# A change to a kernel

A Trainium2 kernel in raw Bass. Each change is traced through the code before it is run; then its result is given, and at the end why.

## The inputs

The reference program's inputs, by name, type and shape:

~~~text
x: float32 [2, 256, 512]
ctx_1024: float32 [2, 512, 128]
mask_SxS2_ff0: float32 [256, 512]
L0_attn_q_weight: float32 [512, 512]
L0_attn_q_scale: float32 [512]
L0_attn_k_weight: float32 [128, 512]
L0_attn_k_scale: float32 [128]
L0_attn_v_weight: float32 [128, 512]
L0_attn_v_scale: float32 [128]
L0_attn_o_weight: float32 [512, 512]
L0_attn_o_scale: float32 [512]
L0_ffn_qweight: int32 [8, 512, 16]
L0_ffn_lut4: float32 [512, 16]
L0_ffn_lut8: float32 [512, 256]
L0_ffn_bias: float32 [512]
~~~

## The kernel

This version passes the check below. Parts that the changes do not touch are left out, as marked.

~~~python
import math
from contextlib import ExitStack
import concourse.bass as bass
from concourse import mybir
F32 = mybir.dt.float32
BF16 = mybir.dt.bfloat16
I32 = mybir.dt.int32
U8 = mybir.dt.uint8
ALU = mybir.AluOpType
ACT = mybir.ActivationFunctionType
AX = mybir.AxisListType
P = 128
B, S, D = 2, 256, 512
T2 = 512
H, G, HD = 32, 8, 16
R = H // G
N = B * S
NT = N // P
DT = D // P
QT = S // P
KV = G * HD
VW = 32
Q_PART = (0, 0, 1, 1, 0, 2)
K_PART = (0, 1, 0, 1, 2, 0)
SLOTS = len(Q_PART)
KR = SLOTS * HD
MX_PARTS = 3
KRM = KR + MX_PARTS
MX_ROWS = MX_PARTS * R
HT = P // HD
EPS = 1e-5
LOWEST = -3.4e38
HUGE = 1e6
SAFE = 1e30
LUT = 16
PLANES = 4
EARLY = 2
LEAVES = 6
BITS = 32
WORDS = D // BITS
UNITS = 2 * B * G
SM_RING = 3
MX_RING = 4
L1 = B * G
X1_KEPT = {L1 + 9: 2, L1 + 10: 3}
ROWS_AHEAD = 2
SCORES_AHEAD = 3
SCORES_FIRST = 2
PT_RING = 3
T_RING = 2
A_RING = 3
Q_SENDS = ((0, 0, 1), (0, 1, 2), (0, 2, 4), (1, 0, 2), (1, 2, 4))
Q_FIRST = 3
SPREAD = (((0, 1, 2, 7, 8, 9), (3, 4, 5, 10, 11, 12)),
          ((1, 2, 3, 15, 17, 19), (7, 8, 9, 21, 23, 25)))
STEPS = (4, 3)
MORE_STEPS = ((G + 1, (0, 5, 6, 6, 6, 3, 0, 0, 0, 0)),
              (2 * G + 1, (0, 0, 0, 9, 0, 0, 0, 0)),
              (3 * G + 1, (0, 0, 0, 0, 0, 0, 0, 0)))
LAG = {"norm_x2": 0, "project_a": 0, "project_o": 0, "ffn": 0, "turn_x1": 0, "second_x1": 0, "third_x1": 0, "turn_o": 0, "turn_x2": 0, "turn_w": 0}
X1_PARTS = ("turn_x1", "second_x1", "third_x1")
Q_STEPS = 13
FIRST_LEAF = 7
POOL_LEAVES = 2 * (L1 - FIRST_LEAF)
CLAMP = 2.0 ** 125
WARM = (28, 28)
def layer(u):
    return u // (B * G)
def batch(u):
    return u // G % B
def group(u):
    return u % G
def key_tiles(u):
    return (T2 if layer(u) else S) // P
def first_chunk(u):
    return sum(key_tiles(v) for v in range(u))
def fills(u):
    return R * QT if layer(u) else R
def row_block(u, i):
    return i % R * QT + i // R
def first_fill(u):
    return sum(fills(v) for v in range(u))
def head_rows(g):
    return slice(g * R % HT, g * R % HT + R)
def upcoming(u):
    if u == 0:
        return [(v, i) for v in range(SCORES_FIRST, SCORES_AHEAD + 1) for i in range(fills(v))]
    if u + SCORES_AHEAD < L1:
        return [(u + SCORES_AHEAD, i) for i in range(fills(u + SCORES_AHEAD))]
    if L1 <= u + 2 < UNITS:
        return [(u + 2, i) for i in range(fills(u + 2))]
    return []
def root_scales():
    scales_ = [1.0]
    for _ in range(3):
        scales_.append(-math.copysign((abs(scales_[-1]) / 2) ** (1 / 3), scales_[-1]))
    return scales_[:0:-1]
ROOT_SCALES = root_scales()
ROOT_GUESS = 0x5EF9DFC0 - (1 << 31)
def table_plan():
    steps, fills_, free_at, merges = [], [], [(i, 0) for i in range(LEAVES)], 0
    for o in range(DT):
        held = []
        for n in range(LUT // 2):
            place, after = (-1, 0) if n == 0 else free_at.pop(0)
            fills_.append((o, n, place, after))
            steps.append(("leaf", o, n, place))
            held.append((0, place))
            while len(held) > 1 and held[-1][0] == held[-2][0]:
                level, source = held.pop()
                into = held.pop()[1]
                merges += 1
                steps.append(("merge", o, level + 1, into, source))
                free_at.append((source, merges))
                held.append((level + 1, into))
    return steps, fills_
def table_pace():
    steps, leaves = table_plan()
    merges = [n for n, step in enumerate(steps) if step[0] == "merge"]
    slots = [(u, k) for u in range(FIRST_LEAF, L1) for k in (0, 1)] + [(u, k) for u in range(L1, UNITS) for k in (0, 2)[:1 + (u < L1 + 5)]]
    slots = slots[:len(leaves)]
    fill_pace = {first_chunk(u) + k: 1 for u, k in slots if u >= L1}
    clamp_pace = {}
    for u, k in slots:
        at = (u + 2, R * QT - 1 if k else R * QT - 3)
        clamp_pace[at] = clamp_pace.get(at, 0) + 1
    pace, done, began = {}, -Q_STEPS, {}
    for u in range(UNITS):
        for k in range(key_tiles(u)):
            c = first_chunk(u) + k
            busy = u in (G + 1, G + 2, G + 3) and k == 0 or layer(u) and k == 3
            pace[c] = 0
            if busy or done == len(merges):
                continue
            if done >= 0:
                whole = sum(step[0] == "leaf" for step in steps[:merges[done]])
                at, half = slots[whole - 1]
                if (u, k) < (at + 1, 0) if not half else (u, k) < (at + 1, 1):
                    continue
                began[done + 1] = c
            pace[c] = 1
            done += 1
    assert done == len(merges)
    for (u, k), (_, _, _, freed) in zip(slots, leaves):
        assert not freed or began[freed] < first_chunk(u) + k
    return pace, fill_pace, clamp_pace
def kernel_body(nc, x_tok, x_T, wq_T, wkv_T, wo_T, scales_in, v_scale, o_scale,
                ctx, ctx_T, mask, qweight, lut4, bias, out):
    SIDE = {c: [] for c in range(2 * first_chunk(UNITS) + 2)}
    def side_at(c, what, t, half=1):
        SIDE[2 * c + half].append((what, t))
    for b in range(B):
        for n, t in enumerate(range(b * QT, (b + 1) * QT)):
            at = 2 * first_chunk(G * (b + 1) + 1)
            for slot, what in zip(SPREAD[b][n], ("turn_o", "project_a", "project_o") + X1_PARTS):
                side_at((at + slot) // 2, what, t, slot % 2)
            at = first_chunk(B * G + G * (b + 1) + 1) if b < B - 1 else first_chunk(UNITS)
            late = b < B - 1
            side_at(at, "norm_x2", t)
            side_at(at + (5 + 2 * n) * late, "turn_x2", t)
            side_at(at + (16 + 2 * n) * late, "ffn", t)
    LAST = 2 * first_chunk(UNITS) + 1
    SIDE[LAST].sort(key=lambda s: ("norm_x2", "turn_x2", "ffn").index(s[0]))
    for o in range(DT):
        side_at(first_chunk(3 * G + 4) + o, "turn_w", o)
    EXTRA = {first_chunk(first) + n: count for first, counts in MORE_STEPS for n, count in enumerate(counts)}
    STEPS_LOW, FILLS_LOW = table_plan()
    PACE, FILL_PACE, CLAMP_PACE = table_pace()
    order = [s for c in sorted(SIDE) for s in SIDE[c] if s[0] not in ("norm_x2", "project_a")]
    PS_USE = {what: n for n, what in enumerate(order)}
    with ExitStack() as stack:
        def sb(name, shape, dt=F32):
            return stack.enter_context(nc.sbuf_tensor(name, shape, dt))
        def sem(name):
            return stack.enter_context(nc.semaphore(name))
        ident = sb("ident", [P, P])
        ones = sb("ones", [P, P])
        xT = sb("xT", [P, DT, N])
        wqT = sb("wqT", [P, DT, D])
        wkvT = sb("wkvT", [P, DT, 2 * KV])
        woT = sb("woT", [P, DT, D])
        x = sb("x", [P, NT, D])
        O = sb("O", [P, NT, D])
        QA = sb("QA", [P, B, HT, DT, S], BF16)
        KA1 = sb("KA1", [P, G, N], BF16)
        KA2 = sb("KA2", [P, G, B * T2], BF16)
        V1 = sb("V1", [P, NT, G, VW])
        V2 = sb("V2", [P, B * T2 // P, G, VW])
        SM = sb("SM", [P, SM_RING, R * QT, T2])
        PTs = sb("PTs", [P, PT_RING, R * S])
        maskq = sb("maskq", [P, QT, T2])
        mx = sb("mx", [P, MX_RING, R * QT])
        mx_left = sb("mx_left", [P, R * QT])
# ... lines 194 to 218 left out
        root = sb("root", [P, 3, QT])
        def free(slot, start, size):
            return SM[:, slot].rearrange("p a t -> p (a t)")[:, start:start + size]
        wq_raw = free(0, 0, DT * D).rearrange("p (i o) -> p i o", i=DT)
        wkv_raw = free(0, DT * D, DT * 2 * KV).rearrange("p (i o) -> p i o", i=DT)
        abs_q = free(0, DT * (D + 2 * KV), D)
        abs_kv = free(0, DT * (D + 2 * KV) + D, 2 * KV)
        wo_raw = free(1, 0, DT * D).rearrange("p (i o) -> p i o", i=DT)
        cT = free(1, DT * D, B * T2)
        cN = free(1, DT * D + B * T2, B * T2)
        qf = (free(2, 0, DT * S).rearrange("p (o n) -> p o n", o=DT), SM[:, 2, DT:2 * DT, S:T2])
        kf = free(2, 2 * T2, N)
        abs_o = SM[:, 2, DT + 1:DT + 1 + D // S, 0:S]
        sv = free(2, 3 * T2, KV)
        identb = free(2, 3 * T2 + KV, P // 2).bitcast(BF16)
        mxb = free(2, 3 * T2 + KV + P // 2, QT * P).bitcast(BF16).rearrange("p (a q n) -> p a q n", a=2, q=QT)
        so = tmp[:]
        B_COL = 8
        q_parts = [flat[:, 0:3 * DT * S].rearrange("p (s o n) -> p s o n", s=3, o=DT)
                   for flat in (O[:].rearrange("p t d -> p (t d)").bitcast(BF16), x[:].rearrange("p t d -> p (t d)").bitcast(BF16))]
        k_parts = V2[:].rearrange("p a g v -> p (a g v)").bitcast(BF16)[:, 0:3 * N].rearrange("p (s n) -> p s n", s=3)
        c_parts = free(0, 0, DT * D).bitcast(BF16)[:, 0:3 * B * T2].rearrange("p (s n) -> p s n", s=3)
        bit = masks[:].rearrange("p o c w b -> p o c (w b)").bitcast(U8).rearrange("p o c (w b k) -> p o c w k b", w=WORDS, k=4)
        OT = wkvT[:, 0, :]
        x2T = wkvT[:, 1:3, :].rearrange("p a (b n) -> p (a b) n", n=P)
        w_low = xT
        def place(n, o):
            return w_low[:, o] if n < 0 else wqT[:, n] if n < DT else leaf[:, n - DT]
        def x1_part(what, t):
            return parts[:, X1_PARTS.index(what), :, t % QT * P:(t % QT + 1) * P]
        def by_dim(row):
            return row.rearrange("p (o d h) -> p o h d", o=DT, d=HD)
        def inputs(row):
            return row.rearrange("p (w k b) -> p w k b", w=WORDS, k=4)
        w_lowT = wqT
        PT = stack.enter_context(nc.psum_tensor("PT", [P, T_RING, 512], F32))
        PA = stack.enter_context(nc.psum_tensor("PA", [P, A_RING, 512], F32))
        PO = stack.enter_context(nc.psum_tensor("PO", [P, 512], F32))
        maxima_rows = [PO[VW * j:VW * j + MX_PARTS, S:2 * S].bitcast(BF16).rearrange("p (r n) -> p r n", r=2) for j in range(2)]
        PM = stack.enter_context(nc.psum_tensor("PM", [P, 512], F32))
        PS = stack.enter_context(nc.psum_tensor("PS", [P, 512], F32))
        def q_psum(b, o):
            bank = PS[:] if (b, o // 2) == (1, 0) else PT[:, 0 if b else o // 2, :]
            return bank[:, (o % 2) * S:(o % 2 + 1) * S]
        LAST_BANKS = {("turn_x2", NT - 1): PA[:, 0], ("ffn", NT - 2): PA[:, 1], ("ffn", NT - 1): PT[:, 0]}
        def ps_bank(what, t):
            return LAST_BANKS.get((what, t), PS[:])
# ... lines 266 to 294 left out
        q_split = sem("q_split")
        c_split = sem("c_split")
        v2_ready = sem("v2_ready")
        mx_split = sem("mx_split")
        rows_full = sem("rows_full")
        rows_out = sem("rows_out")
        qa_ready = [sem(f"qa_ready{n}") for n in range(len(Q_SENDS))]
        ka1_ready = sem("ka1_ready")
        ka2_ready = sem("ka2_ready")
# ... lines 304 to 313 left out
        ps_free = sem("ps_free")
        x1_ready = sem("x1_ready")
        x1_kept = sem("x1_kept")
        x2_ready = sem("x2_ready")
        qa2_first = [sem(f"qa2_first{b}") for b in range(B)]
# ... lines 319 to 322 left out
        def dma_tile(eng, dst, src, s):
            eng.dma_start(dst, src).then_inc(s, 16)
        @block.sync
        def _(sp):
            dma_tile(sp, wkv_raw, wkv_T.rearrange("(t p) n -> p t n", p=P), ld_wkv)
            dma_tile(sp, xT[:], x_T.rearrange("(t p) n -> p t n", p=P), ld_x)
            dma_tile(sp, wq_raw, wq_T.rearrange("(t p) n -> p t n", p=P), ld_wq)
            dma_tile(sp, cT, ctx_T, ld_ctx)
            dma_tile(sp, cN.rearrange("p (t d) -> p t d", d=KV), ctx.rearrange("(t p) d -> p t d", p=P), ld_ctx)
            dma_tile(sp, wo_raw, wo_T.rearrange("(t p) n -> p t n", p=P), ld_wo)
            dma_tile(sp, lut[:], lut4, ld_lut)
            dma_tile(sp, biasb[:], bias.rearrange("(a o) -> a o", a=1).broadcast_to([P, D]), ld_lut)
            def send_k(ka, source, ready):
                for s in range(SLOTS):
                    dma_tile(sp, ka[s * HD:(s + 1) * HD, :, :], source[:, K_PART[s]], ready)
            def send_q(n):
                b, o0, o1 = Q_SENDS[n]
                sp.wait_ge(q_split, 2 + n)
                for s in range(SLOTS):
                    dma_tile(sp, QA[s * HD:(s + 1) * HD, b, :, o0:o1, :], q_parts[b][:, Q_PART[s], o0:o1, :], qa_ready[n])
            sp.wait_ge(q_split, 1)
            send_k(KA1, k_parts, ka1_ready)
            for n in range(len(Q_SENDS)):
                send_q(n)
            sp.wait_ge(qa_ready[-1], 16 * SLOTS)
            dma_tile(sp, x[:], x_tok.rearrange("(t p) d -> p t d", p=P), ld_xn)
            sp.wait_ge(c_split, 1)
            send_k(KA2, c_parts, ka2_ready)
            sp.wait_ge(scales, 4)
            dma_tile(sp, maskq[:], mask.rearrange("(t p) k -> p t k", p=P), ld_mask)
            def rows_of_x1(b, o0, o1, ready):
                for s in range(SLOTS):
                    dma_tile(sp, QA[s * HD:(s + 1) * HD, b, :, o0:o1, :], parts[:, Q_PART[s], o0:o1, :], ready)
            for b in range(B):
                sp.wait_ge(ps_free, PS_USE[(X1_PARTS[-1], QT * (b + 1) - 1)] + 1)
                sp.wait_ge(a_full, first_fill(G * (b + 1)))
                sp.wait_ge(t_full, 2 * first_chunk(G * (b + 1)))
                rows_of_x1(b, 0, EARLY * R * HD // P, qa2_first[b])
                rows_of_x1(b, EARLY * R * HD // P, DT, qa2_rest[b])
            for t in range(NT):
                sp.wait_ge(y_ready, t + 1)
                dma_tile(sp, out[t * P:(t + 1) * P, :], O[:, t, :], y_sent)
            sp.wait_ge(y_sent, 16 * NT)
        @block.gpsimd
        def _(pool):
            own = [0]
            def link(ins):
                own[0] += 1
                ins.then_inc(pool_own, 1)
                pool.wait_ge(pool_own, own[0])
            nc.gpsimd.memset(ones[:], 1.0)
            link(nc.gpsimd.memset(ident[:], 0.0))
            nc.gpsimd.affine_select(out=ident[:], in_=ident[:], compare_op=ALU.not_equal, fill=1.0, base=0,
                                    pattern=[[-1, P]], channel_multiplier=1).then_inc(const_ready, 1)
            link(nc.gpsimd.memset(V1[:], 0.0))
            nc.gpsimd.memset(V1[:, :, :, HD:HD + 1], 1.0).then_inc(const_ready, 1)
            pool.wait_ge(const_ready, 2)
            nc.gpsimd.memset(KA1[KR:KRM], -1.0).then_inc(const_ready, 1)
            pool.wait_ge(const_ready, 3)
            link(nc.gpsimd.memset(mxb, 0.0))
            nc.gpsimd.tensor_copy(identb, ident[:]).then_inc(const_ready, 1)
            nc.gpsimd.tensor_scalar(minus[:], ident[:], -(HD ** 0.5), None, ALU.mult).then_inc(const_ready, 1)
            def split_maxima(u):
                pool.wait_ge(sm_ready, first_fill(u + 1))
                if u >= 2:
                    pool.wait_ge(rows_full, u - 1)
                split_ = [mxb[:, u % 2, :, s * R:(s + 1) * R].rearrange("p q r -> p r q") for s in range(MX_PARTS)]
                whole = mx[:, u % MX_RING, :].rearrange("p (r q) -> p r q", q=QT)
                left = mx_left[:].rearrange("p (r q) -> p r q", q=QT)
                link(nc.gpsimd.tensor_copy(split_[0], whole))
                link(nc.gpsimd.tensor_tensor(left, whole, split_[0], ALU.subtract))
                link(nc.gpsimd.tensor_copy(split_[1], left))
                nc.gpsimd.tensor_tensor(split_[2], left, split_[1], ALU.subtract).then_inc(mx_split, 1)
            def split_context():
                pool.wait_ge(signs, 4)
                link(nc.gpsimd.tensor_tensor(wo_raw[:, 0:2], wo_raw[:, 0:2], wo_raw[:, 2:4], ALU.add))
                yield
                nc.gpsimd.tensor_tensor(abs_o, wo_raw[:, 0].rearrange("p (a o) -> p a o", o=S),
                                        wo_raw[:, 1].rearrange("p (a o) -> p a o", o=S), ALU.add).then_inc(wo_sums, 1)
                yield
                pool.wait_ge(ld_ctx, 32)
                pool.wait_ge(abs_ready, 2)
                pool.wait_ge(signs, 2)
                link(nc.gpsimd.tensor_copy(c_parts[:, 0], cT))
                yield
                link(nc.gpsimd.tensor_tensor(cT, cT, c_parts[:, 0], ALU.subtract))
                yield
                link(nc.gpsimd.tensor_copy(c_parts[:, 1], cT))
                yield
                nc.gpsimd.tensor_tensor(c_parts[:, 2], cT, c_parts[:, 1], ALU.subtract).then_inc(c_split, 1)
                yield
                pool.wait_ge(ka1_ready, 16 * SLOTS)
                link(nc.gpsimd.memset(V2[:], 0.0))
                yield
                link(nc.gpsimd.memset(V2[:, :, :, HD:HD + 1], 1.0))
                nc.gpsimd.tensor_copy(V2[:, :, :, 0:HD], cN.rearrange("p (t g d) -> p t g d", g=G, d=HD)).then_inc(v2_ready, 1)
                yield
                pool.wait_ge(signs, 3)
                pool.wait_ge(scales, 4)
                for i in range(DT):
                    nc.gpsimd.tensor_tensor(woT[:, i, :], woT[:, i, :], so, ALU.mult).then_inc(wo_scaled, 1)
                    yield
            def clamp(o, n, where, merges_before):
                row = place(where, o)
                clamped[0] += 1
                if clamped[0] > POOL_LEAVES:
                    pool.wait_ge(leaf_signed, clamped[0] - POOL_LEAVES)
                else:
                    if clamped[0] == 1:
                        pool.wait_ge(clamps, 1)
                        pool.wait_ge(masks_ready, 1)
                        pool.wait_ge(q_ready, 2 + B * DT)
                    if merges_before:
                        pool.wait_ge(merged, merges_before)
                    link(nc.gpsimd.tensor_scalar(inputs(row), bit[:, o, 0], clamp_scale[:, o, n:n + 1], clamp_bias[:, o, n:n + 1],
                                                 ALU.mult, ALU.add))
                nc.gpsimd.tensor_scalar(row, row, clamp_high[:, o, n:n + 1], clamp_low[:, o, n:n + 1],
                                        ALU.min, ALU.max).then_inc(leaf_ready, 1)
            clamped = [0]
            leaves_left = iter(FILLS_LOW)
            def shift(u):
                for i in range(R * QT):
                    pool.wait_ge(sm_ready, first_fill(u) + i + 1)
                    n = row_block(u, i)
                    row = SM[:, u % SM_RING, n, :]
                    nc.gpsimd.tensor_scalar(row, row, -1.0, mx[:, u % MX_RING, n:n + 1], ALU.mult, ALU.add).then_inc(sub_done, 1)
                    for _ in range(CLAMP_PACE.get((u, i), 0)):
                        clamp(*next(leaves_left))
            between = split_context()
            for u in range(L1):
                split_maxima(u)
                for i in range(R * QT):
                    for _ in range(CLAMP_PACE.get((u, i), 0)):
                        clamp(*next(leaves_left))
                for _ in range(2 * (1 <= u <= 4 or 7 <= u <= 8)):
                    next(between, None)
            for _ in between:
                pass
            def keep_x1(t):
                pool.wait_ge(x1_ready, t + 1)
                nc.gpsimd.tensor_copy(x[:, t].rearrange("p (o h d) -> p o h d", o=DT, d=HD), by_dim(O[:, t])).then_inc(x1_kept, 1)
            for t in range(QT):
                keep_x1(t)
            for u in range(L1, UNITS):
                shift(u)
                if u in X1_KEPT:
                    keep_x1(X1_KEPT[u])
        @block.scalar
        def _(act):
            own = [0]
            def link(ins):
                own[0] += 1
                ins.then_inc(act_own, 1)
                act.wait_ge(act_own, own[0])
            dma_tile(act, planes[:], qweight[:, :, 0:PLANES, :], ld_planes)
            dma_tile(act, scl[:], scales_in, ld_scales)
            dma_tile(act, vo_scales[:, 0:KV], v_scale.rearrange("(a o) -> a o", a=1).broadcast_to([P, KV]), ld_scales)
            dma_tile(act, vo_scales[:, KV:KV + D], o_scale.rearrange("(a o) -> a o", a=1).broadcast_to([P, D]), ld_scales)
            act.wait_ge(ld_wkv, 16)
            nc.scalar.activation(wkvT[:], wkv_raw, ACT.Sign).then_inc(signs, 1)
            act.wait_ge(ld_wq, 16)
            nc.scalar.activation(wqT[:], wq_raw, ACT.Sign).then_inc(signs, 1)
            act.wait_ge(scales, 1)
            act.wait_ge(q_ready, 1)
            nc.scalar.activation(kf, PA[:, 0, :], ACT.Copy, scale=wsum[:, 4:5]).then_inc(q_out, 1)
            act.wait_ge(scales, 2)
            for b in range(B):
                if b == 1:
                    act.wait_ge(ld_wo, 16)
                    link(nc.scalar.activation(woT[:], wo_raw, ACT.Sign))
                    nc.scalar.activation(wo_raw, wo_raw, ACT.Abs).then_inc(signs, 2)
                for o in range(DT):
                    act.wait_ge(q_ready, 2 + b * (DT + 1) + (o | 1))
                    nc.scalar.activation(qf[b][:, o], q_psum(b, o), ACT.Copy,
                                         scale=wsum[:, o:o + 1]).then_inc(q_out, 1)
            def exps(u, k):
                c = first_chunk(u) + k
                if c >= PT_RING:
                    act.wait_ge(pv_done, c - PT_RING + 1)
                for j in range(2):
                    act.wait_ge(t_full, 2 * c + j + 1)
                    nc.scalar.activation(PTs[:, c % PT_RING, j * 512:(j + 1) * 512], PT[:, (2 * c + j) % T_RING, :],
                                         ACT.Exp, scale=-1.0 if layer(u) else 1.0).then_inc(exp_done, 1)
                    if j == 0:
                        for what, t in SIDE[2 * c]:
                            side(what, t)
            def rows(u):
                act.wait_ge(rows_full, u + 1)
                b, g = batch(u), group(u)
                heads = head_rows(g)
                for j in range(2):
                    nc.scalar.activation(QA[KR:KRM, b, heads.start + 2 * j:heads.start + 2 * j + 2, g * R // HT, :], maxima_rows[j],
                                         ACT.Copy).then_inc(rows_out, 1)
            def unload(u):
                act.wait_ge(pv_done, first_chunk(u + 1))
                if u >= 1:
                    act.wait_ge(pm_full, u)
                nc.scalar.activation(OT, PO[:, 0:S], ACT.Copy).then_inc(po_free, 1)
            def side(what, t):
                if what not in ("turn_o", "turn_x2", "turn_w") + X1_PARTS:
                    return
                act.wait_ge(ps_full, PS_USE[(what, t)] + 1)
                turned = ps_bank(what, t).rearrange("p (o n) -> p o n", o=DT)
                if what in ("turn_o", "turn_x2"):
                    nc.scalar.activation(oT2[t % 2], turned, ACT.Copy).then_inc(ps_free, 1)
                if what in X1_PARTS:
                    if what == "turn_x1" and t >= QT:
                        act.wait_ge(qa2_first[t // QT - 1], 16 * SLOTS)
                        act.wait_ge(qa2_rest[t // QT - 1], 16 * SLOTS)
                    nc.scalar.activation(x1_part(what, t), turned, ACT.Copy, scale=HD ** -0.5).then_inc(ps_free, 1)
                if what == "turn_w":
                    nc.scalar.activation(w_lowT[:, :, t * P:(t + 1) * P], turned, ACT.Copy).then_inc(ps_free, 1)
            def fill(o, n, where, merges_before):
                if merges_before:
                    act.wait_ge(merged, merges_before)
                nc.scalar.activation(inputs(place(where, o)), bit[:, o, 0], ACT.Identity, scale=clamp_scale[:, o, n:n + 1],
                                     bias=clamp_bias[:, o, n:n + 1]).then_inc(leaf_signed, 1)
            oT2 = (oT[:], x2T)
            fills_left = iter(FILLS_LOW[POOL_LEAVES:])
            rows(0)
            for u in range(UNITS):
                for k in range(key_tiles(u)):
                    exps(u, k)
                    if u == 0 and k == 0:
                        rows(1)
                    if k == 1 and u + ROWS_AHEAD < L1:
                        rows(u + ROWS_AHEAD)
                    if k == 0 and u >= 1:
                        unload(u - 1)
                    for what, t in SIDE[2 * (first_chunk(u) + k) + 1]:
                        side(what, t)
                    for _ in range(FILL_PACE.get(first_chunk(u) + k, 0)):
                        fill(*next(fills_left))
            unload(UNITS - 1)
            for what, t in SIDE[LAST]:
                side(what, t)
        @block.vector
        def _(dve):
            own = [0]
            def link(ins):
                own[0] += 1
                ins.then_inc(dve_own, 1)
                dve.wait_ge(dve_own, own[0])
            def step(ins):
                own[0] += 1
                ins.then_inc(dve_own, 1)
                value = own[0]
                yield
                dve.wait_ge(dve_own, value)
# ... lines 572 to 584 left out
            def scale(total, given, extra, out_):
                link(vec.tensor_scalar(out_, total, 1.0 / D, 1e-8, ALU.mult, ALU.max))
                return vec.scalar_tensor_tensor(out=out_, in0=out_, scalar=extra, in1=given, op0=ALU.mult, op1=ALU.mult)
            dve.wait_ge(sums_ready, 1)
            scale(PM[:, DT:DT + 1], scl[:, 4:5], 1.0, wsum[:, 4:5]).then_inc(scales, 1)
            dve.wait_ge(sums_ready, 2)
            scale(PM[:, 0:DT], scl[:, 0:4], HD ** -0.5, wsum[:, 0:4]).then_inc(scales, 1)
            def split(src, dst, done):
                yield from step(vec.tensor_copy(dst[0], src))
                yield from step(vec.tensor_tensor(src, src, dst[0], ALU.subtract))
                yield from step(vec.tensor_copy(dst[1], src))
                yield vec.tensor_tensor(dst[2], src, dst[1], ALU.subtract).then_inc(done, 1)
            guards = [0]
            def guard(flag, infinity, *rows):
                def step(ins):
                    guards[0] += 1
                    ins.then_inc(guarded, 1)
                    dve.wait_ge(guarded, guards[0])
                before = guards[0]
                with dve.If_eq(flag, 0):
                    low = guard_tmp[:, 0]
                    high = guard_tmp[:, 1]
                    for row in rows:
                        if len(row.shape) == 3:
                            low, high = (guard_tmp[:, i].rearrange("p (g d) -> p g d", g=G) for i in range(2))
                        step(vec.tensor_scalar(high, row, 0.0, infinity, ALU.max, ALU.min))
# ... lines 611 to 618 left out
            def columns(rows):
                return [rows[:, o, n:n + P] for o in range(rows.shape[1]) for n in range(0, rows.shape[2], P)]
            def finish(steps):
                for _ in steps:
                    pass
            def split_q(n):
                b, o0, o1 = Q_SENDS[n]
                dve.wait_ge(q_out, 1 + b * DT + o1)
                guard(qkv_fits, HUGE * HD ** -0.5, *columns(qf[b][:, o0:o1]))
                return split(qf[b][:, o0:o1], [q_parts[b][:, s, o0:o1] for s in range(3)], q_split)
            all_x, all_w, all_s, most = (limit[:, i:i + 1] for i in range(4))
# ... lines 630 to 648 left out
            for t in range(NT):
                vec.tensor_tensor(V1[:, t, :, 0:HD], PO[:, t * KV:(t + 1) * KV].rearrange("p (g d) -> p g d", g=G),
                                  sv.rearrange("p (g d) -> p g d", g=G), ALU.mult).then_inc(v_out, 1)
            dve.wait_ge(v_out, NT)
            guard(qkv_fits, HUGE, *[V1[:, t, :, 0:HD] for t in range(NT)])
            def output_scales():
                dve.wait_ge(sums_ready, 3)
                link(scale(PS[:], vo_scales[:, KV:KV + D], 1.0, so))
                link(vec.tensor_reduce(all_s, so, AX.X, ALU.add, apply_absolute_value=True))
                link(vec.tensor_scalar(all_s, all_s, 1.0, float(D), ALU.add, ALU.mult))
                link(vec.tensor_tensor(most, most, all_s, ALU.mult))
                vec.tensor_scalar(fits[:, 1:2], most, SAFE, None, ALU.is_lt).then_inc(scales, 2)
                dve.wait_ge(scales, 4)
                dve.reg_load(o_fits, fits[0:1, 1:2])
# ... lines 663 to 695 left out
            def maxima(u, i):
                f = first_fill(u) + i
                dve.wait_ge(a_full, f + 1)
                if u >= MX_RING and i == 0:
                    dve.wait_ge(mx_split, min(u - MX_RING + 1, L1))
                if layer(u):
                    if u >= L1 + SM_RING:
# ... lines 703 to 708 left out
                    if u == L1 + 1 and i == 0:
                        dve.wait_ge(rows_full, L1)
                    n = row_block(u, i)
                    vec.tensor_tensor_reduce(SM[:, u % SM_RING, n, :], PA[:, f % A_RING, :], maskq[:, n % QT, :], 1.0, LOWEST,
# ... lines 713 to 719 left out
            def normalise(u):
# ... lines 721 to 723 left out
                if u >= L1 and group(u) == 0:
                    dve.wait_ge(x1_kept, QT * (batch(u) + 1))
                dve.wait_ge(pm_full, u + 1)
                pm = PM[:, 0:QT * P].rearrange("p (q r v) -> p q r v", q=QT, r=R)
# ... lines 728 to 732 left out
                vec.tensor_tensor(
                    O[:, t:t + QT, group(u) * R * HD:(group(u) + 1) * R * HD].rearrange("p q (r d) -> p q r d", r=R),
                    pm[:, :, :, 0:HD], rsum[:].broadcast_to([P, QT, R, HD]), ALU.mult).then_inc(pm_free, 1)
            def layernorm(src, dst, ready, t):
                n = len(src)
# ... lines 738 to 755 left out
                for i in range(n):
                    given = src[i] if len(dst[i].shape) == 2 else src[i].rearrange("p (o h d) -> p o h d", o=DT, d=HD)
                    vec.tensor_scalar(dst[i], given, mv[:, i, 0:1], y[:, i:i + 1], ALU.subtract, ALU.mult).then_inc(ready, 1)
                yield
                dve.wait_ge(ready, t + n)
            def side(what, t):
                if what == "project_o":
                    if t == 0:
                        dve.wait_ge(ld_xn, 16)
                    dve.wait_ge(ps_full, PS_USE[(what, t)] + 1)
                    guard(o_fits, HUGE, *columns(PS[:].rearrange("p (a n) -> p a n", a=1)))
                    vec.tensor_tensor(tmp[:], PS[:], x[:, t], ALU.add).then_inc(ps_free, 1)
                    yield
                    dve.wait_ge(ps_free, PS_USE[(what, t)] + 1)
                    yield from layernorm([tmp[:]], [by_dim(O[:, t])], x1_ready, t)
                if what == "norm_x2":
                    dve.wait_ge(pm_free, B * G + (t // QT + 1) * G)
                    if t < NT - QT:
                        yield from step(vec.tensor_tensor(tmp[:], O[:, t], x[:, t], ALU.add))
                        yield from layernorm([tmp[:]], [x[:, t]], x2_ready, t)
                    elif t == NT - QT:
                        sums_ = [tmp[:], tmp2[:]]
                        for i in range(QT):
                            ins = vec.tensor_tensor(sums_[i], O[:, t + i], x[:, t + i], ALU.add)
                        yield from step(ins)
                        yield from layernorm(sums_, [x[:, t + i] for i in range(QT)], x2_ready, t)
                if what == "ffn":
                    dve.wait_ge(x2_ready, t + 1)
                    yield from step(vec.tensor_tensor(tmp[:], x[:, t], biasb[:], ALU.add))
                    dve.wait_ge(ps_full, PS_USE[(what, t)] + 1)
                    vec.tensor_tensor(tmp[:], tmp[:], ps_bank(what, t), ALU.add).then_inc(ps_free, 1)
                    yield
                    dve.wait_ge(ps_free, PS_USE[(what, t)] + 1)
                    yield from layernorm([tmp[:]], [O[:, t]], y_ready, t)
            def between():
                for c in sorted(SIDE):
                    for what, t in SIDE[c]:
                        while now[0] < c // 2 + LAG[what]:
                            yield "early"
                        yield from side(what, t)
            def tick():
                next(rest, None)
# ... lines 798 to 825 left out
        def _(pe):
            mm = nc.tensor.matmul
            def sums(cols, total, n, ready):
                pe.wait_ge(abs_ready, ready)
                if n == 1:
                    last = mm(cols, total, ones[:, 0:1], start=True, stop=True)
                else:
                    last = mm(cols, ones[:], total, start=True, stop=True)
                return last
            pe.wait_ge(const_ready, 1)
# ... lines 836 to 844 left out
            def project_q(b, tiles):
                for o in tiles:
                    if (b, o) == (1, 2):
                        pe.wait_ge(q_out, 1 + 2)
                    for i in range(DT):
                        last = mm(q_psum(b, o), wqT[:, i, o * P:(o + 1) * P], xT[:, i, b * S:(b + 1) * S],
                                  start=(i == 0), stop=(i == DT - 1))
                    last.then_inc(q_ready, 1)
# ... lines 853 to 865 left out
            def scores(u, i):
                f = first_fill(u) + i
                b, g = batch(u), group(u)
                if i == 0:
                    if layer(u):
                        pe.wait_ge(ka2_ready, 16 * SLOTS)
                    else:
                        pe.wait_ge(ka1_ready, 16 * SLOTS)
                        sends = [n for n, (sb_, o0, o1) in enumerate(Q_SENDS) if sb_ == b and o0 <= g * R * HD // P < o1]
                        pe.wait_ge(qa_ready[sends[0]], 16 * SLOTS)
                if layer(u) and g == 0 and i == 0:
# ... lines 877 to 883 left out
                if layer(u):
                    h, q = g * R + row_block(u, i) // QT, row_block(u, i) % QT
                    last = mm(PA[:, f % A_RING, :], QA[0:KR, b, h % HT, h // HT, q * P:(q + 1) * P], KA2[0:KR, g, b * T2:(b + 1) * T2], start=True, stop=True)
                else:
                    for q in range(QT):
# ... lines 889 to 904 left out
            def direct(u, k, j):
                c = first_chunk(u) + k
                n = 2 * c + j
                if n < T_RING:
                    pe.wait_ge(q_out, 1 + B * DT)
                else:
                    pe.wait_ge(exp_done, n - T_RING + 1)
                b, g = batch(u), group(u)
                if k == 0 and j == 0:
                    pe.wait_ge(rows_out, 2 * (u + 1))
                mm(PT[:, n % T_RING, :], KA1[0:KRM, g, b * S + k * P:b * S + (k + 1) * P],
                   QA[0:KRM, b, g * R % HT + 2 * j:g * R % HT + 2 * j + 2, g * R // HT, :], start=True, stop=True).then_inc(t_full, 1)
            def turn(u, k, j):
                c = first_chunk(u) + k
                n = 2 * c + j
                pe.wait_ge(exp_done, n - T_RING + 1)
                for i in range(4 * j, 4 * j + 4):
                    if k == 0:
                        pe.wait_ge(sub_done, R * QT * (u - L1) + i // QT + (i % QT) * R + 1)
                    last = nc.tensor.transpose(PT[:, n % T_RING, (i % 4) * P:(i % 4 + 1) * P],
                                               SM[:, u % SM_RING, i, k * P:(k + 1) * P], ident[:])
                last.then_inc(t_full, 1)
            def product(u, k):
                c = first_chunk(u) + k
                pe.wait_ge(exp_done, 2 * c + 2)
                if k == 0 and u >= 1:
                    pe.wait_ge(po_free, u)
                if k == 0 and u < L1:
                    pe.wait_ge(rows_out, 2 * min(u + ROWS_AHEAD + 1, L1))
                V = V2 if layer(u) else V1
                if u == B * G and k == 0:
# ... lines 936 to 941 left out
            def warm(bank, times):
                for _ in range(times):
                    mm(bank[:, 0:P], ones[:], ident[:], start=True, stop=True)
            def ps_claim(what, t, n):
                if (what, t) in LAST_BANKS:
                    return
                if n == 0:
                    pe.wait_ge(scales, 4)
                else:
                    pe.wait_ge(ps_free, n)
            def turn_unit(u):
                pe.wait_ge(po_free, u + 1)
                if u == 0:
                    pe.wait_ge(v_out, NT)
                else:
                    pe.wait_ge(pm_free, u)
                for q in range(QT):
                    last = nc.tensor.transpose(PM[:, q * P:(q + 1) * P], OT[:, q * P:(q + 1) * P], ident[:])
                last.then_inc(pm_full, 1)
            def side(what, t):
                if what == "norm_x2":
                    return
                tile = oT if t % 2 == 0 else x2T
                if what == "project_a":
                    ps_claim("project_o", t, PS_USE[("project_o", t)])
                    pe.wait_ge(wo_scaled, DT)
                    pe.wait_ge(ps_free, PS_USE[("turn_o", t)] + 1)
                    for i in range(DT // 2):
                        mm(PS[:], tile[:, i, :], woT[:, i, :], start=(i == 0), stop=False)
                    return
                if what == "project_o":
                    for i in range(DT // 2, DT):
                        last = mm(PS[:], tile[:, i, :], woT[:, i, :], start=False, stop=(i == DT - 1))
                    last.then_inc(ps_full, 1)
                    return
                n = PS_USE[(what, t)]
                if what == "turn_o":
                    pe.wait_ge(pm_free, (t // QT + 1) * G)
                if what == "turn_x1":
                    pe.wait_ge(x1_ready, t + 1)
                if what == "turn_x2":
                    pe.wait_ge(x2_ready, t + 1)
                if what == "turn_w":
                    pe.wait_ge(merged, (LUT // 2 - 1) * DT)
                if what in X1_PARTS[1:]:
                    pe.wait_ge(const_ready, 5)
                ps_claim(what, t, n)
                bank = ps_bank(what, t)
                if what == "ffn":
                    turned = ("turn_x2", t if t < NT - QT else NT - 1)
                    pe.wait_ge(ps_free, max(PS_USE[turned], PS_USE[("turn_w", DT - 1)]) + 1)
                    for i in range(DT):
                        last = mm(bank, tile[:, i, :], w_lowT[:, i, :], start=(i == 0), stop=(i == DT - 1))
                elif what in X1_PARTS[1:]:
                    last = mm(bank.rearrange("p (o n) -> p o n", o=DT), minus[:], x1_part(X1_PARTS[X1_PARTS.index(what) - 1], t),
                              start=False, stop=True, skip_group_check=True)
                elif what == "turn_x1":
                    for i in range(DT):
                        last = mm(bank[:, i * P:(i + 1) * P], O[:, t, i * P:(i + 1) * P], ident[:],
                                  start=(i == 0), stop=(i == DT - 1), is_transpose=True)
                else:
                    src = {"turn_o": O, "turn_x2": x, "turn_w": w_low}[what]
                    for i in range(DT):
                        last = nc.tensor.transpose(bank[:, i * P:(i + 1) * P], src[:, t, i * P:(i + 1) * P], ident[:])
                last.then_inc(ps_full, 1)
# ... lines 1007 to 1010 left out
            turn_maxima(0)
            for u in range(UNITS):
                ahead = upcoming(u)
                for k in range(key_tiles(u)):
                    due = ahead[k * len(ahead) // key_tiles(u):(k + 1) * len(ahead) // key_tiles(u)]
                    for j in range(2):
                        if layer(u):
                            turn(u, k, j)
                        else:
                            direct(u, k, j)
                        for v, i in due[j * len(due) // 2:(j + 1) * len(due) // 2]:
                            scores(v, i)
                        if j == 0:
                            for what, t in SIDE[2 * (first_chunk(u) + k)]:
                                side(what, t)
                    if k % 2 == 0 and k >= 2:
# ... lines 1027 to 1037 left out
                    if k == 1 and u >= 1:
                        turn_unit(u - 1)
                    if k == 1 and u + ROWS_AHEAD < L1:
                        turn_maxima(u + ROWS_AHEAD)
                    for what, t in SIDE[2 * (first_chunk(u) + k) + 1]:
                        side(what, t)
            product(UNITS - 1, key_tiles(UNITS - 1) - 2)
            product(UNITS - 1, key_tiles(UNITS - 1) - 1)
            turn_unit(UNITS - 1)
            pe.wait_ge(exp_done, 2 * first_chunk(UNITS))
            warm(PT[:, 0], WARM[1])
            for what, t in SIDE[LAST]:
                side(what, t)
_OUT = ((B, S, D), "float32")
def kernel(**inputs):
# ... lines 1053 to 1057 left out
    wk, wv = a["L0_attn_k_weight"], a["L0_attn_v_weight"]
    def by_dim(rows):
        return rows.reshape(-1, KV // HD, HD, *rows.shape[1:]).swapaxes(1, 2).reshape(rows.shape)
    wkv = np.concatenate([by_dim(wk), wv], axis=0)
    ctx = a["ctx_1024"].reshape(B * T2, KV)
    lay = {
        "x_tok": x, "x_T": x.T, "wq_T": by_dim(a["L0_attn_q_weight"]).T, "wkv_T": wkv.T, "wo_T": a["L0_attn_o_weight"].T,
        "scales": np.concatenate([by_dim(a[f"L0_attn_{n}_scale"]).reshape(-1, P).T for n in "qk"], axis=1),
        "v_scale": a["L0_attn_v_scale"], "o_scale": a["L0_attn_o_scale"],
        "ctx": ctx, "ctx_T": by_dim(ctx.T), "mask": a["mask_SxS2_ff0"],
        "qweight": a["L0_ffn_qweight"].reshape(-1, DT, P, WORDS).transpose(2, 1, 0, 3),
        "lut4": a["L0_ffn_lut4"].reshape(DT, P, LUT).transpose(1, 0, 2), "bias": a["L0_ffn_bias"],
# ... lines 1070 to 1072 left out
    for name, v in lay.items():
        v = np.ascontiguousarray(v)
        arrays[f"in_{name}"] = v
        args.append(nc.dram_tensor(f"in_{name}", v.shape, mybir.dt.from_np(v.dtype), kind="ExternalInput").ap())
    out = nc.dram_tensor("out_0", (N, D), F32, kind="ExternalOutput").ap()
# ... lines 1078 to 1081 left out
~~~

## The check

Each version is built for the chip and then run in the instruction-level simulator with its race detector on. The run must end, and the outputs must be finite and agree with the reference within bounds. A version can fail by a data race, a semaphore race, a deadlock, NaN or inf, wrong values, a read of memory that it has not written, or a refusal by the build. The simulator fills memory that was never written with NaN and refuses most reads of bytes that still belong to an earlier tile. The race detector takes semaphore waits and drains, with what follows from them, as order. Queue order serves between TensorE's matmuls and transposes, except in the row-tile case below; on another engine it does not order a compute instruction's write after an earlier compute instruction's read, whatever the distance. It also counts as data races, when nothing orders them, two engines on one PSUM bank and 32-partition quadrant, reads included; two matmuls from different row tiles of one tiling mode into one bank and quadrant; and two Pool instructions in which different Q7 cores both read or both write the same 16 partitions, the cores being counted from each operand's start partition. A wait on an engine's compute instruction covers its earlier compute instructions. Most reads of SBUF or PSUM bytes last written under another tensor's name are refused, padding included.

## Change 1, to the kernel above

~~~diff
--- before.py
+++ after.py
@@ -42,7 +42,6 @@
 SM_RING = 3
 MX_RING = 4
 L1 = B * G
-X1_KEPT = {L1 + 9: 2, L1 + 10: 3}
 ROWS_AHEAD = 2
 SCORES_AHEAD = 3
 SCORES_FIRST = 2
@@ -51,19 +50,21 @@
 A_RING = 3
 Q_SENDS = ((0, 0, 1), (0, 1, 2), (0, 2, 4), (1, 0, 2), (1, 2, 4))
 Q_FIRST = 3
-SPREAD = (((0, 1, 2, 7, 8, 9), (3, 4, 5, 10, 11, 12)),
-          ((1, 2, 3, 15, 17, 19), (7, 8, 9, 21, 23, 25)))
+SPREAD = (((0, 1, 2, 7, 8, 9, 14), (3, 4, 5, 10, 11, 12, 16)),
+          ((1, 2, 3, 15, 17, 19, 27), (7, 8, 9, 21, 23, 25, 29)))
 STEPS = (4, 3)
 MORE_STEPS = ((G + 1, (0, 5, 6, 6, 6, 3, 0, 0, 0, 0)),
               (2 * G + 1, (0, 0, 0, 9, 0, 0, 0, 0)),
               (3 * G + 1, (0, 0, 0, 0, 0, 0, 0, 0)))
-LAG = {"norm_x2": 0, "project_a": 0, "project_o": 0, "ffn": 0, "turn_x1": 0, "second_x1": 0, "third_x1": 0, "turn_o": 0, "turn_x2": 0, "turn_w": 0}
+LAG = {"norm_x2": 0, "keep_x1": 0, "project_a": 0, "project_o": 0, "ffn": 0, "turn_x1": 0, "second_x1": 0, "third_x1": 0, "turn_o": 0, "turn_x2": 0, "turn_w": 0}
 X1_PARTS = ("turn_x1", "second_x1", "third_x1")
 Q_STEPS = 13
 FIRST_LEAF = 7
-POOL_LEAVES = 2 * (L1 - FIRST_LEAF)
+POOL_UNITS = range(FIRST_LEAF, L1 - 2)
+POOL_LEAVES = 2 * len(POOL_UNITS)
 CLAMP = 2.0 ** 125
 WARM = (28, 28)
+C_COLS = 256
 def layer(u):
     return u // (B * G)
 def batch(u):
@@ -117,7 +118,7 @@
 def table_pace():
     steps, leaves = table_plan()
     merges = [n for n, step in enumerate(steps) if step[0] == "merge"]
-    slots = [(u, k) for u in range(FIRST_LEAF, L1) for k in (0, 1)] + [(u, k) for u in range(L1, UNITS) for k in (0, 2)[:1 + (u < L1 + 5)]]
+    slots = [(u, k) for u in POOL_UNITS for k in (0, 1)] + [(u, k) for u in range(L1 + 1, UNITS) for k in (0, 2)[u == L1 + 1:]]
     slots = slots[:len(leaves)]
     fill_pace = {first_chunk(u) + k: 1 for u, k in slots if u >= L1}
     clamp_pace = {}
@@ -152,7 +153,7 @@
     for b in range(B):
         for n, t in enumerate(range(b * QT, (b + 1) * QT)):
             at = 2 * first_chunk(G * (b + 1) + 1)
-            for slot, what in zip(SPREAD[b][n], ("turn_o", "project_a", "project_o") + X1_PARTS):
+            for slot, what in zip(SPREAD[b][n], ("turn_o", "project_a", "project_o") + X1_PARTS + ("keep_x1",)):
                 side_at((at + slot) // 2, what, t, slot % 2)
             at = first_chunk(B * G + G * (b + 1) + 1) if b < B - 1 else first_chunk(UNITS)
             late = b < B - 1
@@ -166,7 +167,7 @@
     EXTRA = {first_chunk(first) + n: count for first, counts in MORE_STEPS for n, count in enumerate(counts)}
     STEPS_LOW, FILLS_LOW = table_plan()
     PACE, FILL_PACE, CLAMP_PACE = table_pace()
-    order = [s for c in sorted(SIDE) for s in SIDE[c] if s[0] not in ("norm_x2", "project_a")]
+    order = [s for c in sorted(SIDE) for s in SIDE[c] if s[0] not in ("norm_x2", "project_a", "keep_x1")]
     PS_USE = {what: n for n, what in enumerate(order)}
     with ExitStack() as stack:
         def sb(name, shape, dt=F32):
@@ -346,7 +347,7 @@
                 send_q(n)
             sp.wait_ge(qa_ready[-1], 16 * SLOTS)
             dma_tile(sp, x[:], x_tok.rearrange("(t p) d -> p t d", p=P), ld_xn)
-            sp.wait_ge(c_split, 1)
+            sp.wait_ge(c_split, B * T2 // C_COLS)
             send_k(KA2, c_parts, ka2_ready)
             sp.wait_ge(scales, 4)
             dma_tile(sp, maskq[:], mask.rearrange("(t p) k -> p t k", p=P), ld_mask)
@@ -403,14 +404,14 @@
                 pool.wait_ge(ld_ctx, 32)
                 pool.wait_ge(abs_ready, 2)
                 pool.wait_ge(signs, 2)
-                link(nc.gpsimd.tensor_copy(c_parts[:, 0], cT))
-                yield
-                link(nc.gpsimd.tensor_tensor(cT, cT, c_parts[:, 0], ALU.subtract))
-                yield
-                link(nc.gpsimd.tensor_copy(c_parts[:, 1], cT))
-                yield
-                nc.gpsimd.tensor_tensor(c_parts[:, 2], cT, c_parts[:, 1], ALU.subtract).then_inc(c_split, 1)
-                yield
+                for n in range(0, B * T2, C_COLS):
+                    cols = slice(n, n + C_COLS)
+                    link(nc.gpsimd.tensor_copy(c_parts[:, 0, cols], cT[:, cols]))
+                    link(nc.gpsimd.tensor_tensor(cT[:, cols], cT[:, cols], c_parts[:, 0, cols], ALU.subtract))
+                    yield
+                    link(nc.gpsimd.tensor_copy(c_parts[:, 1, cols], cT[:, cols]))
+                    nc.gpsimd.tensor_tensor(c_parts[:, 2, cols], cT[:, cols], c_parts[:, 1, cols], ALU.subtract).then_inc(c_split, 1)
+                    yield
                 pool.wait_ge(ka1_ready, 16 * SLOTS)
                 link(nc.gpsimd.memset(V2[:], 0.0))
                 yield
@@ -454,19 +455,12 @@
                 for i in range(R * QT):
                     for _ in range(CLAMP_PACE.get((u, i), 0)):
                         clamp(*next(leaves_left))
-                for _ in range(2 * (1 <= u <= 4 or 7 <= u <= 8)):
+                for _ in range(2 * (1 <= u <= 8)):
                     next(between, None)
             for _ in between:
                 pass
-            def keep_x1(t):
-                pool.wait_ge(x1_ready, t + 1)
-                nc.gpsimd.tensor_copy(x[:, t].rearrange("p (o h d) -> p o h d", o=DT, d=HD), by_dim(O[:, t])).then_inc(x1_kept, 1)
-            for t in range(QT):
-                keep_x1(t)
             for u in range(L1, UNITS):
                 shift(u)
-                if u in X1_KEPT:
-                    keep_x1(X1_KEPT[u])
         @block.scalar
         def _(act):
             own = [0]
@@ -519,6 +513,9 @@
                     act.wait_ge(pm_full, u)
                 nc.scalar.activation(OT, PO[:, 0:S], ACT.Copy).then_inc(po_free, 1)
             def side(what, t):
+                if what == "keep_x1":
+                    act.wait_ge(x1_ready, t + 1)
+                    nc.scalar.activation(x[:, t].rearrange("p (o h d) -> p o h d", o=DT, d=HD), by_dim(O[:, t]), ACT.Copy).then_inc(x1_kept, 1)
                 if what not in ("turn_o", "turn_x2", "turn_w") + X1_PARTS:
                     return
                 act.wait_ge(ps_full, PS_USE[(what, t)] + 1)
@@ -959,7 +956,7 @@
                     last = nc.tensor.transpose(PM[:, q * P:(q + 1) * P], OT[:, q * P:(q + 1) * P], ident[:])
                 last.then_inc(pm_full, 1)
             def side(what, t):
-                if what == "norm_x2":
+                if what in ("norm_x2", "keep_x1"):
                     return
                 tile = oT if t % 2 == 0 else x2T
                 if what == "project_a":
~~~

### Trace

1. The hunks, in order.
- `X1_KEPT` is removed.
- `SPREAD` gains a seventh slot per tile and `LAG` gains `keep_x1`. `POOL_UNITS = range(7, 14)` makes `POOL_LEAVES` 14. `C_COLS` is 256.
- `table_pace` gets new `slots`, which alter `PACE`, `FILL_PACE` and `CLAMP_PACE`.
- `side_at` places `keep_x1`, and `order` excludes it from `PS_USE`.
- SP waits for `c_split` at 4.
- `split_context` works in four column slices. The `between` cadence becomes `1 <= u <= 8`.
- Pool loses `keep_x1`. ACT gains it (reads `O`, writes `x`, increments `x1_kept`). PE returns on it.

2. Placement. `first_chunk(u)` is 2u up to u=16, then 32+4(u-16). For b=0, `at` is 36, so `keep_x1` falls on half-steps 50 and 52 (chunks 25 and 26, half 0). For b=1, `at` is 72, giving 99 and 101 (chunks 49 and 50, half 1). All keys exist in `SIDE`. ACT visits even keys inside `exps` and odd keys after it. On DVE `side` falls through for this name, and `between` finds its `LAG` entry. `PS_USE` is never looked up with the name: PE returns first, and the ACT branch falls to the `not in` return.

3. Could ACT block for ever on `act.wait_ge(x1_ready, t + 1)`? `turn_x1` for t=0 is at half-step 43, and for t=1 at 46. PE waits for `x1_ready` there, and ACT waits for its `ps_full` before reaching 50 or 52. For t=2 and t=3 `turn_x1` is at 87 and 93, ahead of 99 and 101. The wait is already met on arrival, so no new cycle arises.

4. Are the new ACT accesses ordered? The read of `O[:, t]` follows the DVE write through `x1_ready`. The write of `x[:, t]` follows the DVE read `vec.tensor_tensor(tmp[:], PS[:], x[:, t], ALU.add)`, because that precedes the layernorm whose last instruction increments `x1_ready`, and DVE had waited for `ld_xn`. Afterwards, `normalise` overwrites `O` only after `dve.wait_ge(x1_kept, QT * (batch(u) + 1))`: 2 at unit 16 (chunk 32 on) and 4 at unit 24 (chunk 64 on). `norm_x2` reads `x` later on DVE, after the same wait. Only ACT now increments `x1_kept`. The activation has three free dimensions (4, 8, 16), as many as `inputs(...)` in `fill`, and SBUF operands throughout. This closes.

5. Slots. The first 14 are (7..13, 0/1). `(0, 2)[u == L1 + 1:]` gives (17,2) alone, then both halves from 18. Truncated to 32: index 14 is (17,2), 15 is (18,0), 16 is (18,2), and so on to 31, (26,0). ACT gets 18 fills and `FILLS_LOW[14:]` has 18. Clamps fall at units 9..15 (14 of them), then 19..28 (18), in order; `leaves_left` is exactly used up.

6. Do the assertions hold? Merges need leaf counts 2,4,4,6,8,8,8 within each `o`. `done` reaches 0 after chunk 12. The start chunks by hand are:
- o=0: 17, 19, 21, 23, 24, 25, 26.
- o=1: 27, 28, 29, 30, then 44, 45, 46 (slot 15 sets the bound (19,0)).
- o=2: 48, 52, 53, 56, 60, 61, 62.
- o=3: 64, 68, 69, 72, 76, 77, 78.

That is 28, so `done == len(merges)`. Leaf (o,n), n≥1, needs merge 7o+n-6.
- Slot 7 (chunk 21) needs merge 1 at 17.
- Slots 9..15 (23,24,25,26,27,38,40) need 19,21,23,24,25,26,27.
- Slots 17..23 (44,46,48,50,52,54,56) need 28,29,30,44,45,46,48.
- Slots 25..31 (60..72 by twos) need 52,53,56,60,61,62,64.

Every one is strictly earlier. `turn_w` begins at chunk 80, after the last merge at 78.

7. Can leaves deadlock? The clamp for slot (18,0) is at shift (20,5). PE issues scores for unit 20 during unit 18, and the merge starts at chunk 44, in unit 19. The last, (26,0), clamps at (28,5) with scores in unit 26 and the merge at 76, in unit 27. Pool's `leaf_signed` wait needs ACT at unit u only, while the shift holding it is for u+2. The DVE order of `maxima` is partly left out; the printed issue order leaves a unit of distance.

8. Do ACT's fills race with earlier users of the rows? Slot 14 waits for `merged` at 7. That merge read the old leaf, and DVE had needed Pool's `leaf_ready` for it. Slot 16 (o=2, n=0) has no merge wait and writes `xT[:, 2]`. ACT has by then waited for `merged` at 8 and for many `t_full` values from PE instructions after the projections that read `xT`, so those reads are covered. `bit` and the clamp constants come before the merges already waited for.

9. Slices of the context. 1024/256 is 4 slices, and `c_split` rises to 4, matching SP's wait. Within a slice the copy, subtraction and second copy are each linked before the next reads them. The last subtraction is unlinked, but the next slice has other columns of `cT` and `c_parts`, so no write follows a read. Each operand starts at partition 0, so Q7 cores keep their own partitions. Old `wq_raw` readers are covered by `signs` 2 and `abs_ready` 2.

10. Does the later cadence expose `cT` or `cN`? Yields number 2+8+2+4=16, and `next` is called 16 times: context in u=2..5, V2 in u=6, `woT` in u=7 and 8. Maxima of unit 16 overwrites SM slot 1, where both lie. At i=0 DVE waits for `mx_split` 13, incremented by `split_maxima(12)`, which Pool issues after all of that; a wait on an engine's compute instruction covers its earlier compute instructions. `c_parts` in slot 0 is protected by `ka2_ready` in `scores` before unit 18 can be written. No `c_split` wait appears besides SP's among the printed lines.

11. Removed Pool block. Its `x1_ready` waits go with it. `shift` depends on `sm_ready` for its rows and on its own `mx` slot. PE's turns still need every `sub_done`, so Pool's read of `mx` for a unit still precedes the later turns. Nothing printed leaned on the lost wait.

12. Weighing. No fault followed to an end. The riskiest new access is ACT's write of `x[:, t]` with its read of `O[:, t]`, closed by `act.wait_ge(x1_ready, t + 1)` before and the `x1_kept` wait in `normalise` after. The remaining doubt is the left-out DVE pacing. The forecast is a pass.

Verdict before the run: it passes the check (chance of passing: 86 in 100).

### Result

The version passed the check. It also gave the right result on a Trainium2 chip.

## Why change 1 passed

A near version deadlocked:

~~~text
DeadlockException: Deadlock detected!
simulate(): machine quiescent with 13 timeline(s) still parked — deadlock:
  Core 0: PE waits for PL, PL waits for DVE, DVE waits for PE.
  The program has branches, so an instruction said to be still to come may never run.
  Core 0: PE is stuck at I-3849 (EventSemaphore, just before kernel.py:967): wo_scaled (Sem125) is 0 and must be >= 4. PL I-406 (TensorTensor, kernel.py:424) would add 1, but comes 37 instructions after I-339, where PL is stuck; 3 more instructions would add to it.
[cut]
~~~

From that version to this one:

~~~diff
--- before.py
+++ after.py
@@ -456,5 +456,5 @@
                     for _ in range(CLAMP_PACE.get((u, i), 0)):
                         clamp(*next(leaves_left))
-                for _ in range(2 * (1 <= u <= 4 or 7 <= u <= 8)):
+                for _ in range(2 * (1 <= u <= 8)):
                     next(between, None)
             for _ in between:
~~~

The easiest place to break was PE's `pe.wait_ge(wo_scaled, DT)` in `project_a`. For t=0 it falls at half-step 37, the end of chunk 18 in unit 9.

Slicing the context raises the pieces of `split_context` from 12 to 16 (2 for `wo_raw`, 8 context, 2 for V2, 4 for `woT`). The old cadence makes 2·6 = 12 calls in the unit loop, so all four `woT` multiplies would fall to `for _ in between`, after `split_maxima(15)`.

`for _ in range(2 * (1 <= u <= 8)):` makes 16 calls, and `wo_scaled` reaches 4 within Pool's unit 8. Unit 8's scores are issued in unit 5, ahead of PE's wait.

The near version differs only in that line. Its message has PE stuck with `wo_scaled` at 0 of 4 and the first Pool add 37 instructions beyond where Pool is stuck. Pool waits for DVE and DVE for PE.

The printed part of the message does not name those two waits. Likely Pool is in `split_maxima(12)` on `sm_ready`: by that point PE has issued only two of unit 12's four score fills, so 50 of the 52 needed, and DVE likely waits on `a_full`. The rule comes from the code's waits and each engine's issue order; the message confirms the cycle.

The trace in hindsight. The forecast was right. Step 10 came nearest: its count of 16 yields against 16 calls, with "`woT` in u=7 and 8", is the fact that decides the case. It used that count only for the safety of `cT` and `cN`, and never set it against PE's `wo_scaled` wait in unit 9. Step 12 accordingly named ACT's `x` write as the riskiest access, which is sound but not where the near version broke.

The recounts of placement, slots, merge chunks and `mx_split` 13 hold. Step 7 and the doubt in step 12 rested on left-out DVE lines; the pass settles that no deadlock or detected race arose there in the simulator.

To carry over. When a change splits the work of a generator that an engine's loop advances a fixed number of times per unit, recount pieces against calls, then check that the last piece's increment is issued before the unit in which its consumer's wait would stop the producer's own inputs.
